# A change to a kernel

A Trainium2 kernel in raw Bass. Each change is traced through the code before it is run; then its result is given, and at the end why.

## The kernel

This version passes the check below.

~~~python
from contextlib import ExitStack
from types import SimpleNamespace
import concourse.bass as bass
from concourse import mybir
ALU = mybir.AluOpType
ACT = mybir.ActivationFunctionType
AX = mybir.AxisListType
F32 = mybir.dt.float32
F32R = mybir.dt.float32r
BF16 = mybir.dt.bfloat16
U32 = mybir.dt.uint32
P = 128
EPS = 1e-5
NEG = -1e30
def wait(eng, sem, value):
    if not (isinstance(value, int) and value <= 0):
        eng.wait_ge(sem, value)
def build(nc, x, noise, ln1_w, ln1_b, ln2_w, ln2_b, Wq, Wk, Wv, Wo, bo, Wr, br, Wn, bn, Wsk, bsk,
          W1, b1, W2, b2, out):
    B, T, C = x.shape
    H, _, HS = Wq.shape
    E, _, HF = W1.shape
    K = 2
    N = B * T
    J = 4
    G = J * P
    NG = N // G
    NB = P // T
    CH = HF // P
    MG = K * N // G + E
    ER = N + G
    RW = 132
    LW = 96
    NL = 2 * E + 1
    FAR = 1 << 24
    SCALE = float(C) ** -0.5
    assert C == P and HS == 32 and T == 32 and H * HS == C and NG % 2 == 0 and MG % 2 == 0
    xt = x.rearrange("b t c -> (b t) c").rearrange("(n p) c -> p n c", p=P)
    noise_t = noise.rearrange("b t e -> (b t) e").rearrange("(n p) e -> p n e", p=P)
    out_t = out.rearrange("b t c -> (b t) c").rearrange("(n p) c -> p n c", p=P)
    rows = nc.dram_tensor("expert_rows", [E * ER + E * G, RW], F32, kind="Internal").ap()
    results = nc.dram_tensor("expert_results", [K * N, C], F32, kind="Internal").ap()
    results_t = results.rearrange("(k n p) c -> p k n c", k=K, p=P)
    wsplit = nc.dram_tensor("split_weights", [E * P, 4 * HF], F32, kind="Internal").ap()
    biases = nc.dram_tensor("biases", [E * P, CH + 1], F32, kind="Internal").ap()
    ctx = ExitStack()
    with ctx:
        def sb(name, shape, dt=F32):
            return ctx.enter_context(nc.sbuf_tensor(name, shape, dt))
        def sem(name):
            return ctx.enter_context(nc.semaphore(name))
        ident = sb("ident", [P, P])
        before = sb("before", [P, P], BF16)
        ones = sb("ones", [P, P], BF16)
        zeros = sb("zeros", [P, P])
        causal = sb("causal", [P, T])
        in_batch = sb("in_batch", [P, NB, T])
        expert_no = sb("expert_no", [P, E])
        wq = sb("wq", [C, H, HS])
        wk = sb("wk", [C, H, HS])
        wv = sb("wv", [C, H, HS])
        wo = sb("wo", [C, C])
        wrouter = sb("wrouter", [C, LW])
        brouter = sb("brouter", [P, NL])
        bo_row = sb("bo_row", [P, C])
        norm1 = sb("norm1", [C, 2])
        norm2 = sb("norm2", [C, 2])
        one = sb("one", [P, 1])
        xres = sb("xres", [P, N // P, C])
        noise_sb = sb("noise_sb", [P, N // P, E])
        gates = sb("gates", [P, N // P, K])
        fill = sb("fill", [P, E])
        stats = sb("stats", [P, 2, J, 6])
        moments = sb("moments", [P, 2, J, 2])
        var_eps = sb("var_eps", [P, 2, J])
        log_var = sb("log_var", [P, 2, J])
        rstd0 = sb("rstd0", [P, 2, J])
        newt_a = sb("newt_a", [P, 2, J])
        newt_b = sb("newt_b", [P, 2, J])
        rstd = sb("rstd", [P, 2, J])
        z1 = sb("z1", [P, 2, J, C])
        z2 = sb("z2", [P, 2, J, C])
        hT = sb("hT", [C, G])
        qT = sb("qT", [C, G])
        kT = sb("kT", [C, G])
        v_sb = sb("v_sb", [P, 2, J, C])
        sc = sb("sc", [P, H, J, T])
        sc_m = sb("sc_m", [P, H, J, T])
        smax = sb("smax", [P, H, J])
        probs = sb("probs", [P, H, J, T])
        psum_row = sb("psum_row", [P, H, J])
        prec = sb("prec", [P, H, J])
        pn = sb("pn", [P, H, J, T])
        pT = sb("pT", [P, 2, H, J, T])
        oT = sb("oT", [C, J, NB, T])
        nT = sb("nT", [C, G])
        logit = sb("logit", [P, J, NL])
        nabs = sb("nabs", [P, J, E])
        nexp = sb("nexp", [P, J, E])
        nlog = sb("nlog", [P, J, E])
        spl = sb("spl", [P, J, E])
        nsp = sb("nsp", [P, J, E])
        noisy = sb("noisy", [P, J, E])
        top = sb("top", [P, J, 8])
        top_i = sb("top_i", [P, J, 8], U32)
        top_f = sb("top_f", [P, K, J])
        hot = sb("hot", [P, K, J, E])
        hot_any = sb("hot_any", [P, J, E], BF16)
        gdiff = sb("gdiff", [P, J])
        gexp = sb("gexp", [P, J])
        gden = sb("gden", [P, J])
        gfirst = sb("gfirst", [P, J])
        gsecond = sb("gsecond", [P, J])
        keep = sb("keep", [P, J])
        rowno = sb("rowno", [P, J, E])
        rowhot = sb("rowhot", [P, K * J, E])
        rows_of = sb("rows_of", [P, 2, K * J], U32)
        token = sb("token", [P, K, J])
        pay = sb("pay", [P, 2, K, J, RW])
        blocks_of = sb("blocks_of", [P, E])
        over = sb("over", [P, E, NG])
        steps512 = sb("steps512", [P, NG])
        below = sb("below", [P, E, E])
        ends3 = sb("ends3", [P, E, E])
        ends = sb("ends", [P, E])
        block_no = sb("block_no", [P, MG])
        past = sb("past", [P, MG, E])
        jump = sb("jump", [P, E])
        past_jump = sb("past_jump", [P, MG, E])
        exp_f = sb("exp_f", [P, MG])
        row_f = sb("row_f", [P, MG])
        weights_at = sb("weights_at", [P, MG], U32)
        rows_at = sb("rows_at", [P, MG], U32)
        fill_u = sb("fill_u", [P, E], U32)
        region_no = sb("region_no", [P, E])
        count = sb("count", [P, E])
        row_part = sb("row_part", [P, MG])
        blank = sb("blank", [P, J, RW])
        wraw = sb("wraw", [P, 2 * HF])
        wcut = sb("wcut", [P, 4 * HF], F32R)
        bias_t = sb("bias_t", [P, E, CH + 1])
        wexp = sb("wexp", [P, 2, 4 * HF], F32R)
        bexp = sb("bexp", [P, 2, CH + 1])
        xg = sb("xg", [P, 2, J, RW])
        words = sb("words", [P, 2, J], U32)
        x32 = sb("x32", [C, G])
        xhi = sb("xhi", [C, 2, G], F32R)
        xlo = sb("xlo", [C, 2, G], F32R)
        h32 = sb("h32", [P, 2, G])
        hhi = sb("hhi", [P, CH, G], F32R)
        hlo = sb("hlo", [P, CH, G], F32R)
        yT = sb("yT", [C, G])
        yrow = sb("yrow", [P, 2, J, C])
        yin = pay[:, :, :, :, 0:C]
        half = z1
        fin = z2
        ps = ctx.enter_context(nc.psum_tensor("ps", [P, 8, 512], F32))
        s = SimpleNamespace(**{n: sem(n) for n in (
            "x_in0 x_in1 consts_in biases_in ident_set batch_mask causal_made mask_set pool_consts router_zeroed noise_in "
            "raw_in cut_high cut_low cut_out bias_out blank_set blank_word blank_out pay_zeroed "
            "norm1 norm1_log norm1_r0 norm2 norm2_log norm2_r0 "
            "z1T_made hT_made q_made q_copied k_made k_copied v_made v_copied s_made s_masked s_max s_less exp_made "
            "p_sum p_inv p_norm pT_made o_made oT_made wo_made x1_made bo_added "
            "z2T_made nT_made logits_made route noise_exp noise_log gate_exp rank_made pay_word token_next pay_made "
            "sent0 sent1 "
            "table pads_out "
            "e_in0 e_in1 w_in0 w_in1 words_kept xgT_made x32_made x_hi x_lo h_made h32_made h_hi h_lo y_made yT_made yrow_made yrow_copied "
            "res_out0 res_out1 "
            "f_in0 f_in1 f_half f_made f_out0 f_out1").split()})
        norm_step, norm_log, norm_r0 = [s.norm1, s.norm2], [s.norm1_log, s.norm2_log], [s.norm1_r0, s.norm2_r0]
        x_in, sent, e_in, w_in = ([s.x_in0, s.x_in1], [s.sent0, s.sent1], [s.e_in0, s.e_in1],
                                 [s.w_in0, s.w_in1])
        res_out, f_in, f_out = [s.res_out0, s.res_out1], [s.f_in0, s.f_in1], [s.f_out0, s.f_out1]
        NORM = 7
        ROUTE = 21
        SENT = 16 * K * J
        CONSTS = 16 * 11
        TABLE = 13
        pay_u = pay[:].bitcast(U32)
        blank_u = blank[:].bitcast(U32)
        xg_u = xg[:].bitcast(U32)
        def pair(n, par, per):
            if isinstance(n, int):
                return (n // 2) * per
            return n * (per // 2) - par * (per // 2)
        def tiles(a, n):
            return a[:, bass.ds(n * J, J), :]
        def tile(a, n, j):
            return a[:, bass.ds(n * J + j, 1), :]
        def pipeline(eng, step):
            for t in range(-2, 3):
                step(t, t % 2)
            with eng.Fori(3, NG - 4, 2) as t:
                step(t, 1)
                step(t + 1, 0)
            for t in range(NG - 3, NG + 3):
                step(t, t % 2)
        def apart(eng, *waits):
            known = [(q, v if isinstance(v, int) else eng.to_reg(v)) for q, v in waits]
            if not all(isinstance(v, int) for _, v in known):
                eng.wait_ge(s.pool_consts, 1)
            for q, v in known:
                wait(eng, q, v)
        def live(n):
            return not isinstance(n, int) or 0 <= n < NG
        def upto(n):
            return min(n, NG) if isinstance(n, int) else n
        block = ctx.enter_context(nc.Block())
        @block.sync
        def _(sp):
            def load_x(n, par):
                apart(sp, (s.norm1, (n - 1) * NORM))
                sp.dma_start(tiles(xres, n), xt[:, bass.ds(n * J, J), :]).then_inc(x_in[par], 16)
            load_x(0, 0)
            load_x(1, 1)
            sp.dma_start(norm1[:, 0:1], ln1_w.unsqueeze(1)).then_inc(s.consts_in, 16)
            sp.dma_start(norm1[:, 1:2], ln1_b.unsqueeze(1)).then_inc(s.consts_in, 16)
            sp.dma_start(norm2[:, 0:1], ln2_w.unsqueeze(1)).then_inc(s.consts_in, 16)
            sp.dma_start(norm2[:, 1:2], ln2_b.unsqueeze(1)).then_inc(s.consts_in, 16)
            sp.dma_start(wq[:], Wq.rearrange("h c s -> c h s")).then_inc(s.consts_in, 16)
            sp.dma_start(wk[:], Wk.rearrange("h c s -> c h s")).then_inc(s.consts_in, 16)
            sp.dma_start(wv[:], Wv.rearrange("h c s -> c h s")).then_inc(s.consts_in, 16)
            sp.dma_start(wo[:], Wo).then_inc(s.consts_in, 16)
            sp.wait_ge(s.router_zeroed, 1)
            sp.dma_start(wrouter[:, 0:E], Wr).then_inc(s.consts_in, 16)
            sp.dma_start(wrouter[:, E:2 * E], Wn).then_inc(s.consts_in, 16)
            sp.dma_start(wrouter[:, 2 * E:NL], Wsk).then_inc(s.consts_in, 16)
            sp.dma_start(bo_row[:], bo.partition_broadcast(P)).then_inc(s.biases_in, 16)
            sp.dma_start(brouter[:, 0:E], br.partition_broadcast(P)).then_inc(s.biases_in, 16)
            sp.dma_start(brouter[:, E:2 * E], bn.partition_broadcast(P)).then_inc(s.biases_in, 16)
            sp.dma_start(brouter[:, 2 * E:NL], bsk.partition_broadcast(P)).then_inc(s.biases_in, 16)
            sp.dma_start(noise_sb[:], noise_t).then_inc(s.noise_in, 16)
            with sp.Fori(2, NG - 1, 2) as n:
                load_x(n, 0)
                load_x(n + 1, 1)
            with nc.allow_non_contiguous_dma(reason="a few KB of biases"):
                for e in range(E):
                    sp.dma_start(bias_t[:, e, 0:CH], b1[e].rearrange("(k p) -> p k", p=P)).then_inc(s.biases_in, 16)
                    sp.dma_start(bias_t[:, e, CH:CH + 1], b2[e].unsqueeze(1)).then_inc(s.biases_in, 16)
            sp.wait_ge(s.biases_in, 16 * (4 + 2 * E))
            sp.dma_start(biases.rearrange("(e p) k -> p e k", p=P), bias_t[:]).then_inc(s.bias_out, 16)
            sp.wait_ge(s.blank_word, 1)
            for e in range(E):
                sp.dma_start(rows[E * ER + e * G:E * ER + (e + 1) * G, :].rearrange("(p j) c -> p j c", j=J),
                             blank[:]).then_inc(s.blank_out, 16)
            sp.wait_ge(s.table, TABLE)
            for e in range(E):
                first = sp.value_load(fill_u[0:1, e:e + 1], min_val=0, max_val=E * ER - G)
                sp.dma_start(rows[bass.ds(first, G), :].rearrange("(p j) c -> p j c", j=J),
                             blank[:]).then_inc(s.pads_out, 16)
            sp.wait_ge(s.blank_out, 16 * E)
            sp.wait_ge(s.pads_out, 16 * E)
            sp.wait_ge(s.bias_out, 16)
            sp.wait_ge(s.cut_out, 16 * E)
            for q in sent:
                sp.wait_ge(q, SENT * NG // 2)
            def load_block(i, par):
                row = sp.value_load(rows_at[0:1, bass.ds(i, 1)], min_val=0, max_val=E * ER + (E - 1) * G)
                at = sp.value_load(weights_at[0:1, bass.ds(i, 1)], min_val=0, max_val=(E - 1) * P)
                apart(sp, (s.x32_made, i - 1),
                          (s.words_kept, i - 1))
                sp.dma_start(xg[:, par], rows[bass.ds(row, G), :].rearrange("(p j) c -> p j c", j=J)
                             ).then_inc(e_in[par], 16)
                apart(sp, (s.yT_made, i - 1))
                sp.dma_start(wexp[:, par].bitcast(F32), wsplit[bass.ds(at, P), :]).then_inc(w_in[par], 16)
                sp.dma_start(bexp[:, par], biases[bass.ds(at, P), :]).then_inc(w_in[par], 16)
            load_block(0, 0)
            load_block(1, 1)
            with sp.Fori(2, MG - 1, 2) as i:
                load_block(i, 0)
                load_block(i + 1, 1)
            for q in res_out:
                sp.wait_ge(q, 16 * J * MG // 2)
            def load_results(n, par):
                apart(sp, (s.f_made, n - 1))
                for k in range(K):
                    sp.dma_start(yin[:, par, k], results_t[:, k, bass.ds(n * J, J), :]).then_inc(f_in[par], 16)
            load_results(0, 0)
            load_results(1, 1)
            with sp.Fori(2, NG - 1, 2) as n:
                load_results(n, 0)
                load_results(n + 1, 1)
        @block.tensor
        def _(pe):
            def transposes(to, of, ready):
                for j in range(J):
                    m = nc.tensor.transpose(to[:, j * P:(j + 1) * P], of[:, j], ident[:])
                m.then_inc(ready, 1)
            def step(t, par):
                odd = 1 - par
                n = t
                if live(n):
                    apart(pe, (s.k_copied, n + 1),
                              (s.oT_made, n - 1))
                    for j in range(J):
                        for b in range(NB):
                            for h in range(H):
                                at = slice(j * P + b * T, j * P + (b + 1) * T)
                                m = nc.tensor.matmul(ps[b * T:(b + 1) * T, h, j * T:(j + 1) * T],
                                                     qT[h * HS:(h + 1) * HS, at], kT[h * HS:(h + 1) * HS, at],
                                                     start=True, stop=True,
                                                     tile_position=(h * HS, b * T))
                    m.then_inc(s.s_made, 1)
                n = t + 1
                if live(n):
                    pe.wait_ge(s.norm1, (n + 1) * NORM)
                    wait(pe, s.x1_made, n - 2)
                    transposes(ps[:, 4, :], z1[:, odd], s.z1T_made)
                n = t - 2
                if live(n):
                    pe.wait_ge(s.norm2, (n + 1) * NORM)
                    wait(pe, s.k_copied, upto(n + 3))
                    transposes(ps[:, 6, :], z2[:, par], s.z2T_made)
                n = t + 1
                if live(n):
                    pe.wait_ge(s.hT_made, n + 1)
                    nc.tensor.matmul(ps[:, 4, :], wq[:].rearrange("c h s -> c (h s)"), hT[:],
                                     start=True, stop=True).then_inc(s.q_made, 1)
                    wait(pe, s.nT_made, n - 2)
                    nc.tensor.matmul(ps[:, 6, :], wk[:].rearrange("c h s -> c (h s)"), hT[:],
                                     start=True, stop=True).then_inc(s.k_made, 1)
                n = t - 3
                if live(n):
                    pe.wait_ge(s.route, n * ROUTE + 10)
                    wait(pe, s.route, n * ROUTE)
                    for j in range(J):
                        rank = ps[:, 7, 384 + j * E:384 + (j + 1) * E]
                        nc.tensor.matmul(rank, before[:], hot_any[:, j, :], start=True, stop=(j == 0))
                        for i in range(j):
                            nc.tensor.matmul(rank, ones[:], hot_any[:, i, :], start=False, stop=(i == j - 1))
                    for j in range(J):
                        m = nc.tensor.matmul(ps[:, 7, 416:416 + E], ones[:], hot_any[:, j, :],
                                             start=(j == 0), stop=(j == J - 1))
                    m.then_inc(s.rank_made, 1)
                n = t - 1
                if live(n):
                    apart(pe, (s.pT_made, n + 1),
                              (s.s_masked, upto(n + 2)))
                    for j in range(J):
                        for h in range(H):
                            for b in range(NB):
                                m = nc.tensor.matmul(ps[h * HS:(h + 1) * HS, b, P + j * T:P + (j + 1) * T],
                                                     v_sb[b * T:(b + 1) * T, odd, j, h * HS:(h + 1) * HS],
                                                     pT[b * T:(b + 1) * T, odd, h, j, :], start=True, stop=True,
                                                     tile_position=(b * T, h * HS))
                    m.then_inc(s.o_made, 1)
                n = t + 1
                if live(n):
                    wait(pe, s.v_copied, n)
                    for j in range(J):
                        m = nc.tensor.matmul(ps[:, 5, j * P:(j + 1) * P], hT[:, j * P:(j + 1) * P],
                                             wv[:].rearrange("c h s -> c (h s)"), start=True, stop=True)
                    m.then_inc(s.v_made, 1)
                n = t - 1
                if live(n):
                    pe.wait_ge(s.oT_made, n + 1)
                    wait(pe, s.q_copied, upto(n + 3))
                    for j in range(J):
                        m = nc.tensor.matmul(ps[:, 4, j * P:(j + 1) * P], oT[:, j].rearrange("c b t -> c (b t)"),
                                             wo[:], start=True, stop=True)
                    m.then_inc(s.wo_made, 1)
                n = t - 2
                if live(n):
                    pe.wait_ge(s.nT_made, n + 1)
                    wait(pe, s.route, n * ROUTE)
                    for j in range(J):
                        m = nc.tensor.matmul(ps[:, 7, j * LW:(j + 1) * LW], nT[:, j * P:(j + 1) * P], wrouter[:],
                                             start=True, stop=True)
                    m.then_inc(s.logits_made, 1)
            pe.wait_ge(s.pool_consts, 1)
            pe.wait_ge(s.consts_in, CONSTS)
            pipeline(nc.tensor, step)
            def rows_in(i, par):
                pe.wait_ge(e_in[par], pair(i, par, 16) + 16)
                wait(pe, s.x32_made, i)
                transposes(ps[:, 5, :], xg[:, par, :, 0:C], s.xgT_made)
            def rows_out(i):
                wait(pe, s.yT_made, i + 1)
                wait(pe, s.yrow_copied, i)
                transposes(ps[:, 6, :], yT[:].rearrange("c (j p) -> c j p", j=J), s.yrow_made)
            def experts(i, par, first=False, last=False):
                pe.wait_ge(s.x_lo, i + 1)
                pe.wait_ge(w_in[par], pair(i, par, 32) + 32)
                for c in range(CH):
                    w_hi = wexp[:, par, c * P:(c + 1) * P]
                    w_lo = wexp[:, par, 2 * HF + c * P:2 * HF + (c + 1) * P]
                    wait(pe, s.h32_made, (i - 1) * CH + c + 1)
                    nc.tensor.matmul(ps[:, c, :], w_hi, xhi[:, par], start=True, stop=False)
                    nc.tensor.matmul(ps[:, c, :], w_hi, xlo[:, par], start=False, stop=False)
                    nc.tensor.matmul(ps[:, c, :], w_lo, xhi[:, par], start=False, stop=True).then_inc(s.h_made, 1)
                if not last:
                    rows_in(i + 1, 1 - par)
                if not first:
                    rows_out(i - 1)
                wait(pe, s.yT_made, i)
                for c in range(CH):
                    w_hi = wexp[:, par, HF + c * P:HF + (c + 1) * P]
                    w_lo = wexp[:, par, 3 * HF + c * P:3 * HF + (c + 1) * P]
                    pe.wait_ge(s.h_lo, i * CH + c + 1)
                    nc.tensor.matmul(ps[:, 4, :], w_hi, hhi[:, c], start=(c == 0), stop=False)
                    nc.tensor.matmul(ps[:, 4, :], w_lo, hhi[:, c], start=False, stop=False)
                    m = nc.tensor.matmul(ps[:, 4, :], w_hi, hlo[:, c], start=False, stop=(c == CH - 1))
                m.then_inc(s.y_made, 1)
            pe.wait_ge(s.route, NG * ROUTE)
            pe.wait_ge(s.x1_made, NG)
            pe.wait_ge(s.nT_made, NG)
            rows_in(0, 0)
            experts(0, 0, first=True)
            with nc.tensor.Fori(1, MG - 2, 2) as i:
                experts(i, 1)
                experts(i + 1, 0)
            experts(MG - 1, 1, last=True)
            rows_out(MG - 1)
        @block.scalar
        def _(act):
            def norm_power(w, n):
                act.wait_ge(norm_step[w], n * NORM + 3)
                nc.scalar.activation(log_var[:, w], var_eps[:, w], ACT.Ln).then_inc(norm_log[w], 1)
                act.wait_ge(norm_log[w], n + 1)
                nc.scalar.activation(rstd0[:, w], log_var[:, w], ACT.Exp, scale=-0.5).then_inc(norm_r0[w], 1)
            def step(t, par):
                odd = 1 - par
                n = t + 2
                if live(n):
                    norm_power(0, n)
                n = t - 3
                if live(n):
                    act.wait_ge(s.route, n * ROUTE + 2)
                    nc.scalar.activation(nexp[:], nabs[:], ACT.Exp, scale=-1.0).then_inc(s.noise_exp, 1)
                    act.wait_ge(s.noise_exp, n + 1)
                    nc.scalar.activation(nlog[:], nexp[:], ACT.Ln, bias=one[:]).then_inc(s.noise_log, 1)
                n = t + 1
                if live(n):
                    act.wait_ge(s.z1T_made, n + 1)
                    wait(act, s.v_made, n)
                    nc.scalar.activation(hT[:], ps[:, 4, :], ACT.Identity, bias=norm1[:, 1:2],
                                         scale=norm1[:, 0:1]).then_inc(s.hT_made, 1)
                n = t - 2
                if live(n):
                    act.wait_ge(s.z2T_made, n + 1)
                    wait(act, s.logits_made, n)
                    nc.scalar.activation(nT[:], ps[:, 6, :], ACT.Identity, bias=norm2[:, 1:2],
                                         scale=norm2[:, 0:1]).then_inc(s.nT_made, 1)
                n = t
                if live(n):
                    act.wait_ge(s.s_less, n + 1)
                    wait(act, s.p_norm, n)
                    nc.scalar.activation(probs[:], sc_m[:], ACT.Exp, scale=SCALE).then_inc(s.exp_made, 1)
                n = t - 3
                if live(n):
                    act.wait_ge(s.route, n * ROUTE + 11)
                    nc.scalar.activation(gexp[:], gdiff[:], ACT.Exp).then_inc(s.gate_exp, 1)
                n = t + 1
                if live(n):
                    act.wait_ge(s.q_made, n + 1)
                    wait(act, s.s_made, n)
                    nc.scalar.activation(qT[:], ps[:, 4, :], ACT.Copy).then_inc(s.q_copied, 1)
                    act.wait_ge(s.k_made, n + 1)
                    nc.scalar.activation(kT[:], ps[:, 6, :], ACT.Copy).then_inc(s.k_copied, 1)
                n = t - 1
                if live(n):
                    act.wait_ge(s.o_made, n + 1)
                    wait(act, s.wo_made, n)
                    nc.scalar.activation(oT[:], ps[:, 0:NB, P:2 * P].rearrange("c b (j t) -> c j b t", t=T),
                                         ACT.Copy).then_inc(s.oT_made, 1)
                n = t + 1
                if live(n):
                    act.wait_ge(s.v_made, n + 1)
                    wait(act, s.o_made, n - 1)
                    nc.scalar.activation(v_sb[:, odd].rearrange("p j c -> p (j c)"), ps[:, 5, :],
                                         ACT.Copy).then_inc(s.v_copied, 1)
                n = t - 1
                if live(n):
                    norm_power(1, n)
            act.wait_ge(s.consts_in, CONSTS)
            act.wait_ge(s.pool_consts, 1)
            pipeline(nc.scalar, step)
            def affine_rows(i):
                act.wait_ge(s.xgT_made, i + 1)
                wait(act, s.x_lo, i)
                nc.scalar.activation(x32[:], ps[:, 5, :], ACT.Identity, bias=norm2[:, 1:2],
                                     scale=norm2[:, 0:1]).then_inc(s.x32_made, 1)
            def experts(i, par, last=False):
                for c in range(CH):
                    act.wait_ge(s.h_made, i * CH + c + 1)
                    wait(act, s.h_lo, i * CH + c - 1)
                    nc.scalar.activation(h32[:, c % 2], ps[:, c, :], ACT.Relu,
                                         bias=bexp[:, par, c:c + 1]).then_inc(s.h32_made, 1)
                if not last:
                    affine_rows(i + 1)
                act.wait_ge(s.y_made, i + 1)
                wait(act, s.yrow_made, i)
                nc.scalar.activation(yT[:], ps[:, 4, :], ACT.Identity,
                                     bias=bexp[:, par, CH:CH + 1]).then_inc(s.yT_made, 1)
            affine_rows(0)
            experts(0, 0)
            with nc.scalar.Fori(1, MG - 2, 2) as i:
                experts(i, 1)
                experts(i + 1, 0)
            experts(MG - 1, 1, last=True)
            def store(n, par):
                act.wait_ge(s.f_made, n + 1)
                act.dma_start(out_t[:, bass.ds(n * J, J), :], fin[:, par]).then_inc(f_out[par], 16)
            with nc.scalar.Fori(0, NG - 1, 2) as n:
                store(n, 0)
                store(n + 1, 1)
            for q in f_out:
                act.wait_ge(q, 16 * NG // 2)
        @block.vector
        def _(dve):
            ev = nc.vector
            def norm_stats(w, n):
                for j in range(J):
                    m = ev.bn_stats(stats[:, w, j:j + 1], tile(xres, n, j))
                m.then_inc(norm_step[w], 1)
                apart(dve, (norm_step[w], n * NORM + 1))
                for j in range(J):
                    m = ev.bn_aggr(moments[:, w, j], stats[:, w, j])
                m.then_inc(norm_step[w], 1)
                dve.wait_ge(norm_step[w], n * NORM + 2)
                ev.tensor_scalar(var_eps[:, w], moments[:, w, :, 1], EPS, None, ALU.add).then_inc(norm_step[w], 1)
            def norm_rows(w, n, z):
                dve.wait_ge(norm_r0[w], n + 1)
                ev.tensor_tensor(newt_a[:, w], rstd0[:, w], rstd0[:, w], ALU.mult).then_inc(norm_step[w], 1)
                dve.wait_ge(norm_step[w], n * NORM + 4)
                ev.scalar_tensor_tensor(newt_b[:, w], newt_a[:, w], -0.5, var_eps[:, w], ALU.mult,
                                        ALU.mult).then_inc(norm_step[w], 1)
                dve.wait_ge(norm_step[w], n * NORM + 5)
                ev.scalar_tensor_tensor(rstd[:, w], newt_b[:, w], 1.5, rstd0[:, w], ALU.add,
                                        ALU.mult).then_inc(norm_step[w], 1)
                dve.wait_ge(norm_step[w], n * NORM + 6)
                for j in range(J):
                    m = ev.tensor_scalar(z[:, j:j + 1], tile(xres, n, j), moments[:, w, j, 0:1], rstd[:, w, j:j + 1],
                                         ALU.subtract, ALU.mult)
                m.then_inc(norm_step[w], 1)
            def step(t, par):
                odd = 1 - par
                n = t + 2
                if live(n):
                    apart(dve, (x_in[par], pair(n, par, 16) + 16))
                    norm_stats(0, n)
                n = t - 3
                if live(n):
                    dve.wait_ge(s.logits_made, n + 1)
                    ev.tensor_tensor(logit[:], ps[:, 7, 0:J * LW].rearrange("p (j l) -> p j l", j=J)[:, :, 0:NL],
                                     brouter[:].unsqueeze(1).to_broadcast([P, J, NL]), ALU.add).then_inc(s.route, 1)
                    dve.wait_ge(s.route, n * ROUTE + 1)
                    zn = logit[:, :, E:2 * E]
                    ev.scalar_tensor_tensor(nabs[:], zn, -1.0, zn, ALU.mult, ALU.max).then_inc(s.route, 1)
                n = t + 2
                if live(n):
                    wait(dve, s.z1T_made, n - 1)
                    norm_rows(0, n, z1[:, par])
                n = t - 3
                if live(n):
                    zn = logit[:, :, E:2 * E]
                    dve.wait_ge(s.noise_log, n + 1)
                    ev.scalar_tensor_tensor(spl[:], zn, 0.0, nlog[:], ALU.max, ALU.add).then_inc(s.route, 1)
                    dve.wait_ge(s.route, n * ROUTE + 3)
                    ev.tensor_tensor(nsp[:], spl[:], tiles(noise_sb, n), ALU.mult).then_inc(s.route, 1)
                    dve.wait_ge(s.route, n * ROUTE + 4)
                    ev.tensor_tensor(noisy[:], nsp[:], logit[:, :, 0:E], ALU.add).then_inc(s.route, 1)
                    apart(dve, (s.route, n * ROUTE + 5))
                    for j in range(J):
                        m = ev.max(top[:, j], noisy[:, j])
                    m.then_inc(s.route, 1)
                    apart(dve, (s.route, n * ROUTE + 6))
                    for j in range(J):
                        m = ev.max_index(top_i[:, j], top[:, j], noisy[:, j])
                    m.then_inc(s.route, 1)
                    dve.wait_ge(s.route, n * ROUTE + 7)
                    ev.tensor_copy(top_f[:], top_i[:, :, 0:K].rearrange("p j k -> p k j")).then_inc(s.route, 1)
                    dve.wait_ge(s.route, n * ROUTE + 8)
                    ev.tensor_tensor(hot[:].rearrange("p k j e -> p (k j) e"),
                                     top_f[:].rearrange("p k j -> p (k j)").unsqueeze(2).to_broadcast([P, K * J, E]),
                                     expert_no[:].unsqueeze(1).to_broadcast([P, K * J, E]),
                                     ALU.is_equal).then_inc(s.route, 1)
                    dve.wait_ge(s.route, n * ROUTE + 9)
                    wait(dve, s.rank_made, n)
                    ev.tensor_tensor(hot_any[:], hot[:, 0], hot[:, 1], ALU.add).then_inc(s.route, 1)
                    ev.tensor_tensor(gdiff[:], top[:, :, 1], top[:, :, 0], ALU.subtract).then_inc(s.route, 1)
                n = t
                if live(n):
                    dve.wait_ge(s.s_made, n + 1)
                    ev.tensor_tensor(sc[:], ps[:, 0:H, 0:P].rearrange("p h (j u) -> p h j u", u=T),
                                     causal[:].unsqueeze(1).unsqueeze(1).to_broadcast([P, H, J, T]),
                                     ALU.add).then_inc(s.s_masked, 1)
                    dve.wait_ge(s.s_masked, n + 1)
                    ev.tensor_reduce(smax[:], sc[:], AX.X, ALU.max).then_inc(s.s_max, 1)
                    dve.wait_ge(s.s_max, n + 1)
                    wait(dve, s.exp_made, n)
                    ev.tensor_tensor(sc_m[:], sc[:], smax[:].unsqueeze(3).to_broadcast([P, H, J, T]),
                                     ALU.subtract).then_inc(s.s_less, 1)
                n = t - 3
                if live(n):
                    ev.tensor_scalar(keep[:], logit[:, :, 2 * E], 0.0, None, ALU.is_le).then_inc(s.route, 1)
                    dve.wait_ge(s.gate_exp, n + 1)
                    ev.tensor_scalar(gden[:], gexp[:], 1.0, None, ALU.add).then_inc(s.route, 1)
                    dve.wait_ge(s.route, n * ROUTE + 13)
                    ev.reciprocal(gfirst[:], gden[:]).then_inc(s.route, 1)
                    dve.wait_ge(s.route, n * ROUTE + 14)
                    ev.tensor_tensor(tiles(gates, n)[:, :, 0:1], gfirst[:].unsqueeze(2), keep[:].unsqueeze(2),
                                     ALU.mult).then_inc(s.route, 1)
                    ev.tensor_tensor(gsecond[:], gexp[:], gfirst[:], ALU.mult).then_inc(s.route, 1)
                    dve.wait_ge(s.route, n * ROUTE + 16)
                    ev.tensor_tensor(tiles(gates, n)[:, :, 1:2], gsecond[:].unsqueeze(2), keep[:].unsqueeze(2),
                                     ALU.mult).then_inc(s.route, 1)
                n = t
                if live(n):
                    dve.wait_ge(s.exp_made, n + 1)
                    ev.tensor_reduce(psum_row[:], probs[:], AX.X, ALU.add).then_inc(s.p_sum, 1)
                    dve.wait_ge(s.p_sum, n + 1)
                    ev.reciprocal(prec[:], psum_row[:]).then_inc(s.p_inv, 1)
                    dve.wait_ge(s.p_inv, n + 1)
                    ev.tensor_tensor(pn[:], probs[:], prec[:].unsqueeze(3).to_broadcast([P, H, J, T]),
                                     ALU.mult).then_inc(s.p_norm, 1)
                    dve.wait_ge(s.p_norm, n + 1)
                    wait(dve, s.o_made, n - 1)
                    ev.transpose(pT[:, par].rearrange("p h j t -> p (h j t)"),
                                 pn[:].rearrange("p h j t -> p (h j t)")).then_inc(s.pT_made, 1)
                n = t - 3
                if live(n):
                    dve.wait_ge(s.rank_made, n + 1)
                    ev.tensor_tensor(rowno[:], ps[:, 7, 384:384 + J * E].rearrange("p (j e) -> p j e", e=E),
                                     fill[:].unsqueeze(1).to_broadcast([P, J, E]), ALU.add).then_inc(s.route, 1)
                    dve.wait_ge(s.route, n * ROUTE + 18)
                    for k in range(K):
                        m = ev.tensor_tensor(rowhot[:, k * J:(k + 1) * J], hot[:, k], rowno[:], ALU.mult)
                    m.then_inc(s.route, 1)
                    dve.wait_ge(s.route, n * ROUTE + 19)
                    wait(dve, sent[odd], pair(n, odd, SENT))
                    with nc.allow_low_precision(reason="a sum of row numbers below 2 ** 24"):
                        ev.tensor_reduce(rows_of[:, odd], rowhot[:], AX.X, ALU.add).then_inc(s.route, 1)
                    ev.tensor_tensor(fill[:], fill[:], ps[:, 7, 416:416 + E], ALU.add).then_inc(s.route, 1)
                n = t - 1
                if live(n):
                    dve.wait_ge(s.wo_made, n + 1)
                    dve.wait_ge(s.bo_added, n + 1)
                    ev.tensor_tensor(tiles(xres, n), ps[:, 4, :].rearrange("p (j c) -> p j c", j=J), tiles(xres, n),
                                     ALU.add).then_inc(s.x1_made, 1)
                    apart(dve, (s.x1_made, n + 1))
                    norm_stats(1, n)
                    wait(dve, s.z2T_made, n - 1)
                    wait(dve, s.pay_made, n - 1)
                    norm_rows(1, n, z2[:, odd])
            dve.wait_ge(s.pool_consts, 1)
            ev.tensor_reduce(causal[:], in_batch[:].rearrange("p b u -> p u b"), AX.X, ALU.add).then_inc(s.causal_made, 1)
            dve.wait_ge(s.causal_made, 1)
            dve.wait_ge(s.biases_in, 16 * 4)
            dve.wait_ge(s.noise_in, 16)
            pipeline(nc.vector, step)
            dve.wait_ge(s.route, NG * ROUTE)
            ev.tensor_tensor(count[:], fill[:], region_no[:], ALU.subtract).then_inc(s.table, 1)
            dve.wait_ge(s.table, 1)
            ev.tensor_tensor(over[:], count[:].unsqueeze(2).to_broadcast([P, E, NG]),
                             steps512[:].unsqueeze(1).to_broadcast([P, E, NG]), ALU.is_gt).then_inc(s.table, 1)
            dve.wait_ge(s.table, 2)
            ev.tensor_reduce(blocks_of[:], over[:], AX.X, ALU.add).then_inc(s.table, 1)
            dve.wait_ge(s.table, 3)
            ev.tensor_tensor(ends3[:], below[:], blocks_of[:].unsqueeze(1).to_broadcast([P, E, E]),
                             ALU.mult).then_inc(s.table, 1)
            dve.wait_ge(s.table, 4)
            ev.tensor_reduce(ends[:], ends3[:], AX.X, ALU.add).then_inc(s.table, 1)
            ev.tensor_scalar(jump[:], blocks_of[:], float(-G), float(ER), ALU.mult, ALU.add).then_inc(s.table, 1)
            dve.wait_ge(s.table, 6)
            ev.tensor_tensor(past[:], ends[:].unsqueeze(1).to_broadcast([P, MG, E]),
                             block_no[:].unsqueeze(2).to_broadcast([P, MG, E]), ALU.is_le).then_inc(s.table, 1)
            dve.wait_ge(s.table, 7)
            ev.tensor_tensor(past_jump[:], past[:], jump[:].unsqueeze(1).to_broadcast([P, MG, E]),
                             ALU.mult).then_inc(s.table, 1)
            ev.tensor_reduce(exp_f[:], past[:], AX.X, ALU.add).then_inc(s.table, 1)
            dve.wait_ge(s.table, 9)
            ev.tensor_reduce(row_part[:], past_jump[:], AX.X, ALU.add).then_inc(s.table, 1)
            ev.tensor_scalar(weights_at[:], exp_f[:], float(E - 1), float(P), ALU.min, ALU.mult).then_inc(s.table, 1)
            dve.wait_ge(s.table, 11)
            ev.scalar_tensor_tensor(rows_at[:], block_no[:], float(G), row_part[:], ALU.mult,
                                    ALU.add).then_inc(s.table, 1)
            ev.tensor_copy(fill_u[:], fill[:]).then_inc(s.table, 1)
            def split_rows(i, par):
                dve.wait_ge(s.x32_made, i + 1)
                wait(dve, s.h_made, (i - 1) * CH)
                ev.tensor_copy(xhi[:, par], x32[:]).then_inc(s.x_hi, 1)
                dve.wait_ge(s.x_hi, i + 1)
                ev.tensor_tensor(xlo[:, par], x32[:], xhi[:, par].bitcast(F32), ALU.subtract).then_inc(s.x_lo, 1)
            def copy_rows(i, par):
                dve.wait_ge(s.yrow_made, i + 1)
                wait(dve, res_out[par], pair(i, par, 16 * J))
                ev.tensor_copy(yrow[:, par].rearrange("p j c -> p (j c)"), ps[:, 6, :]).then_inc(s.yrow_copied, 1)
            def experts(i, par, first=False, last=False):
                wait(dve, s.y_made, i)
                for c in range(CH):
                    dve.wait_ge(s.h32_made, i * CH + c + 1)
                    ev.tensor_copy(hhi[:, c], h32[:, c % 2]).then_inc(s.h_hi, 1)
                    dve.wait_ge(s.h_hi, i * CH + c + 1)
                    ev.tensor_tensor(hlo[:, c], h32[:, c % 2], hhi[:, c].bitcast(F32), ALU.subtract).then_inc(s.h_lo, 1)
                    if c == 1:
                        wait(dve, res_out[par], pair(i, par, 16 * J))
                        ev.tensor_copy(words[:, par], xg_u[:, par, :, C]).then_inc(s.words_kept, 1)
                if not last:
                    split_rows(i + 1, 1 - par)
                if not first:
                    copy_rows(i - 1, 1 - par)
            split_rows(0, 0)
            experts(0, 0, first=True)
            with nc.vector.Fori(1, MG - 2, 2) as i:
                experts(i, 1)
                experts(i + 1, 0)
            experts(MG - 1, 1, last=True)
            copy_rows(MG - 1, 1)
            def combine(n, par):
                dve.wait_ge(f_in[par], pair(n, par, 32) + 32)
                for j in range(J):
                    m = ev.scalar_tensor_tensor(half[:, par, j:j + 1], yin[:, par, 0, j:j + 1],
                                                tile(gates, n, j)[:, 0, 0:1], tile(xres, n, j), ALU.mult, ALU.add)
                m.then_inc(s.f_half, 1)
                dve.wait_ge(s.f_half, n + 1)
                wait(dve, f_out[par], pair(n, par, 16))
                for j in range(J):
                    m = ev.scalar_tensor_tensor(fin[:, par, j:j + 1], yin[:, par, 1, j:j + 1],
                                                tile(gates, n, j)[:, 0, 1:2], half[:, par, j:j + 1], ALU.mult, ALU.add)
                m.then_inc(s.f_made, 1)
            combine(0, 0)
            combine(1, 1)
            with nc.vector.Fori(2, NG - 1, 2) as n:
                combine(n, 0)
                combine(n + 1, 1)
        @block.gpsimd
        def _(pool):
            g = nc.gpsimd
            g.memset(wrouter[:], 0.0).then_inc(s.router_zeroed, 1)
            g.memset(ident[:], 0.0).then_inc(s.ident_set, 1)
            g.memset(in_batch[:], 0.0).then_inc(s.mask_set, 1)
            g.memset(before[:], 1.0).then_inc(s.mask_set, 1)
            g.memset(below[:], 1.0).then_inc(s.mask_set, 1)
            g.memset(ones[:], 1.0)
            g.memset(one[:], 1.0)
            g.iota(expert_no[:], [[1, E]], base=0, channel_multiplier=0, allow_small_or_imprecise_dtypes=True)
            g.iota(fill[:], [[ER, E]], base=0, channel_multiplier=0, allow_small_or_imprecise_dtypes=True)
            g.iota(region_no[:], [[ER, E]], base=0, channel_multiplier=0, allow_small_or_imprecise_dtypes=True)
            g.iota(steps512[:], [[G, NG]], base=0, channel_multiplier=0, allow_small_or_imprecise_dtypes=True)
            g.iota(block_no[:], [[1, MG]], base=0, channel_multiplier=0, allow_small_or_imprecise_dtypes=True)
            pool.wait_ge(s.ident_set, 1)
            g.affine_select(ident[:], ident[:], pattern=[[-1, P]], compare_op=ALU.not_equal, fill=1.0, base=0,
                            channel_multiplier=1)
            pool.wait_ge(s.mask_set, 3)
            g.affine_select(in_batch[:], in_batch[:], pattern=[[-T, NB], [-1, T]], compare_op=ALU.is_ge, fill=NEG,
                            base=0, channel_multiplier=1).then_inc(s.batch_mask, 1)
            pool.wait_ge(s.batch_mask, 1)
            g.affine_select(in_batch[:], in_batch[:], pattern=[[-T, NB], [0, T]], compare_op=ALU.is_ge, fill=0.0,
                            base=0, channel_multiplier=1)
            g.affine_select(before[:], before[:], pattern=[[1, P]], compare_op=ALU.is_gt, fill=0.0, base=0,
                            channel_multiplier=-1)
            g.affine_select(below[:], below[:], pattern=[[1, E], [-1, E]], compare_op=ALU.is_ge, fill=0.0, base=0,
                            channel_multiplier=0).then_inc(s.pool_consts, 1)
            g.iota(token[:], [[N, K], [P, J]], base=0, channel_multiplier=1,
                   allow_small_or_imprecise_dtypes=True).then_inc(s.token_next, 1)
            g.memset(pay[:], 0.0).then_inc(s.pay_zeroed, 1)
            g.memset(blank[:], 0.0).then_inc(s.blank_set, 1)
            pool.wait_ge(s.blank_set, 1)
            g.iota(blank_u[:, :, C:C + 1], [[0, J]], base=FAR, channel_multiplier=0).then_inc(s.blank_word, 1)
            def load_raw(e):
                pool.dma_start(wraw[:, 0:HF], W1[e]).then_inc(s.raw_in, 16)
                pool.dma_start(wraw[:, HF:2 * HF].rearrange("p (k c) -> p k c", c=C),
                               W2[e].rearrange("(k p) c -> p k c", p=P)).then_inc(s.raw_in, 16)
            def split_weights(e):
                pool.wait_ge(s.raw_in, 32 * (e + 1))
                wait(pool, s.cut_out, 16 * e)
                g.tensor_copy(wcut[:, 0:2 * HF], wraw[:]).then_inc(s.cut_high, 1)
                pool.wait_ge(s.cut_high, e + 1)
                g.tensor_tensor(wcut[:, 2 * HF:4 * HF], wraw[:], wcut[:, 0:2 * HF].bitcast(F32),
                                ALU.subtract).then_inc(s.cut_low, 1)
                pool.wait_ge(s.cut_low, e + 1)
                pool.dma_start(wsplit[e * P:(e + 1) * P, :], wcut[:].bitcast(F32)).then_inc(s.cut_out, 16)
                if e + 1 < E:
                    load_raw(e + 1)
            def step(t, par):
                odd = 1 - par
                n = t - 2
                if live(n):
                    apart(pool, (s.norm2, (n + 1) * NORM),
                                (sent[par], pair(n, par, SENT)))
                    for k in range(K):
                        g.tensor_copy(pay[:, par, k, :, 0:C], z2[:, par])
                    apart(pool, (s.token_next, n + 1))
                    g.tensor_copy(pay_u[:, par, :, :, C], token[:]).then_inc(s.pay_made, 1)
                    apart(pool, (s.pay_made, n + 1))
                    g.tensor_scalar(token[:], token[:], float(G), None, ALU.add).then_inc(s.token_next, 1)
                n = t + 2
                if live(n):
                    apart(pool, (s.norm1, (n + 1) * NORM))
                    g.tensor_tensor(tiles(xres, n), tiles(xres, n), bo_row[:].unsqueeze(1).to_broadcast([P, J, C]),
                                    ALU.add).then_inc(s.bo_added, 1)
                n = t - 3
                if live(n):
                    apart(pool, (s.route, n * ROUTE + 20),
                                (s.pay_made, n + 1))
                    for k in range(K):
                        for j in range(J):
                            g.indirect_dma_start(rows, bass.IndirectOffsetOnAxis(
                                ap=rows_of[:, odd, k * J + j:k * J + j + 1], axis=0),
                                pay[:, odd, k, j, :], None).then_inc(sent[odd], 16)
                if isinstance(t, int):
                    e = t + 2 if t < NG // 2 else t - (NG - 3) + 5
                    if e < E:
                        split_weights(e)
            pool.wait_ge(s.pay_zeroed, 1)
            pool.wait_ge(s.biases_in, 16 * 4)
            load_raw(0)
            pipeline(nc.gpsimd, step)
            def scatter(i, par):
                apart(pool, (s.yrow_copied, i + 1))
                for j in range(J):
                    g.indirect_dma_start(results, bass.IndirectOffsetOnAxis(ap=words[:, par, j:j + 1], axis=0),
                                         yrow[:, par, j, :], None, bounds_check=K * N - 1,
                                         oob_is_err=False).then_inc(res_out[par], 16)
            with nc.gpsimd.Fori(0, MG - 1, 2) as i:
                scatter(i, 0)
                scatter(i + 1, 1)
_INS = ['r_x', 'r_noise', 'L0_rec_ln1_w', 'L0_rec_ln1_b', 'L0_rec_ln2_w', 'L0_rec_ln2_b', 'L0_rec_Wq', 'L0_rec_Wk',
        'L0_rec_Wv', 'L0_rec_Wo', 'L0_rec_bo', 'L0_rec_Wr', 'L0_rec_br', 'L0_rec_Wn', 'L0_rec_bn', 'L0_rec_Wsk',
        'L0_rec_bsk', 'L0_rec_W1', 'L0_rec_b1', 'L0_rec_W2', 'L0_rec_b2']
def kernel(**inputs):
    import numpy as _np
    import concourse.bacc as _bacc
    from concourse import mybir as _mybir
    from concourse.bass_utils import run_bass_kernel_spmd as _run
    nc = _bacc.Bacc("TRN2", target_bir_lowering=False, num_devices=1)
    arrays, args = {}, []
    for name in _INS:
        a = _np.ascontiguousarray(inputs[name])
        arrays[f"in_{name}"] = a
        args.append(nc.dram_tensor(f"in_{name}", a.shape, _mybir.dt.from_np(a.dtype), kind="ExternalInput").ap())
    out = nc.dram_tensor("out_0", inputs['r_x'].shape, _mybir.dt.float32, kind="ExternalOutput").ap()
    build(nc, *args, out)
    r = _run(nc, [arrays], core_ids=[0])
    return r.results[0]["out_0"]
~~~

## The check

Each version is built for the chip and then run in the instruction-level simulator with its race detector on. The run must end, and the outputs must be finite and agree with the reference within bounds. A version can fail by a data race, a semaphore race, a deadlock, NaN or inf, wrong values, a read of memory that it has not written, or a refusal by the build. The simulator fills memory that was never written with NaN and refuses most reads of bytes that still belong to an earlier tile.

## Change 1, to the kernel above

~~~diff
--- before.py
+++ after.py
@@ -188,9 +188,9 @@
         def tile(a, n, j):
             return a[:, bass.ds(n * J + j, 1), :]
         def pipeline(eng, step):
-            for t in range(-2, 3):
+            for t in range(-2, 5):
                 step(t, t % 2)
-            with eng.Fori(3, NG - 4, 2) as t:
+            with eng.Fori(5, NG - 4, 2) as t:
                 step(t, 1)
                 step(t + 1, 0)
             for t in range(NG - 3, NG + 3):
@@ -406,7 +406,9 @@
             pe.wait_ge(s.nT_made, NG)
             rows_in(0, 0)
             experts(0, 0, first=True)
-            with nc.tensor.Fori(1, MG - 2, 2) as i:
+            experts(1, 1)
+            experts(2, 0)
+            with nc.tensor.Fori(3, MG - 2, 2) as i:
                 experts(i, 1)
                 experts(i + 1, 0)
             experts(MG - 1, 1, last=True)
@@ -702,7 +704,9 @@
                     copy_rows(i - 1, 1 - par)
             split_rows(0, 0)
             experts(0, 0, first=True)
-            with nc.vector.Fori(1, MG - 2, 2) as i:
+            experts(1, 1)
+            experts(2, 0)
+            with nc.vector.Fori(3, MG - 2, 2) as i:
                 experts(i, 1)
                 experts(i + 1, 0)
             experts(MG - 1, 1, last=True)
~~~

### Trace

1. Hunks in order.
   - `pipeline`: the prologue goes from t = -2..2 to t = -2..4, and the register loop starts at 5. Every engine's `step` is affected, because `pipeline` is called on tensor, scalar, vector and gpsimd.
   - Tensor: `experts(1, 1)` and `experts(2, 0)` are peeled and the loop starts at 3. It touches PSUM banks 0-6, `xg`, `wexp`, `h_made`, `y_made`.
   - Vector: the same peel. It touches `xhi`, `xlo`, `hhi`, `hlo`, `words`, `yrow`, `res_out`.

2. Coverage of t. Originally -2..2, then 3..NG-4, then NG-3..NG+2. Now -2..4, then 5..NG-4, then the tail. With NG even, NG-5 is odd, so the trips (5,6) to (NG-5, NG-4) meet the tail for NG of 10 or more. Parity: t = 3 gives `t % 2` = 1 and t = 4 gives 0, as `step(t, 1)` and `step(t + 1, 0)` did. NG is not printed as a number.

3. Do integer and register forms agree at t = 3, 4? `pair(5, 1, 16)` is (5 // 2)*16 = 32, and the register form is 5*8 - 8 = 32. `pair(4, 0, SENT)` is 2*SENT in both. `live` and `upto` now test real bounds. For n = t + 3, `upto` only clips at NG. Waits of tensor, scalar and vector keep their values; these three steps contain nothing else that depends on the type of t.

4. Does anything else depend on t being an int? The gpsimd step does: `if isinstance(t, int): e = t + 2 if t < NG // 2 else t - (NG - 3) + 5`, then `if e < E: split_weights(e)`. E follows from the rank layout: `384 + J * E` must stop at the totals column 416, so 4E = 32 and E = 8.

5. Trips before the change: t = -2..2 gives e = 0..4; t = NG-3, NG-2, NG-1 gives e = 5, 6, 7; later e is 8 or more. Each expert is split once.

6. Trips after it, for NG of 10 or more: t = -2..4 gives e = 0..6. The tail formula is unchanged, so t = NG-3.. gives 5, 6, 7 again. The call sequence is 0,1,2,3,4,5,6,5,6,7. By the formula, for NG = 8, t = 4 is not below 4, so e = 4 - 5 + 5 = 4 follows e = 5, and the tail adds 5, 6, 7; repetition remains.

7. Do the waits tolerate the repeat? After the first split of 6, `load_raw(7)` has been issued, so `raw_in` heads for 256, `cut_high` and `cut_low` are at 7, and `cut_out` heads for 112.
   - Second `split_weights(5)`: `pool.wait_ge(s.raw_in, 32 * (e + 1))` asks 192, already passed. The two DMAs of `load_raw(7)` writing `wraw` need 256, and no other wait on `raw_in` exists. No wait on `raw_in` orders `g.tensor_copy(wcut[:, 0:2 * HF], wraw[:])`, which reads `wraw`, after them.
   - `wait(pool, s.cut_out, 16 * e)` asks 80. The split-of-6 DMA out of `wcut` completes at 112, so this wait does not order the copy's overwrite of `wcut` after that read.
   - `cut_low` asks 6, already 7, so the outgoing DMA does not wait for this call's subtraction writing the low half.

8. Could elapsed time rescue it? Several trips separate t = 4 from t = NG-3, so those first pairs may not overlap in time, yet the waits on `raw_in` and `cut_out` do not order them. The next call has no such gap: the second split of 5 ends by issuing `load_raw(6)` into `wraw` (total 288), and the second split of 6 soon asks only 224 and reads `wraw`. Its `cut_out` request of 96 also ignores the fresh outgoing DMA reading `wcut`. The Trainium skill's DMA page says the ordering a kernel author has is the completion semaphore, at its full count; here that count belongs to earlier transfers.

9. Values too: the second split of 5 would cut `wraw` holding expert 7's weights and store them in rows 5*P of `wsplit`. `cut_out` reaches 160 while sync waits for 128, so that wait alone does not show the last stores to `wsplit` complete. The repeated calls wait only for counts already passed, so they hang nothing here.

10. Peeled experts: `experts(1, 1)` waits `w_in[1]` at 0 + 32 and `rows_in(2, 0)` waits `e_in[0]` at 32; the register forms give the same. MG is even, so 3..MG-2 ends as before. The vector `copy_rows(0, 0)` uses `pair` = 0. These close.

11. Weighing: the repeated `split_weights` reads and rewrites `wraw` and `wcut` with stale counts, certain in every order and met at t = NG-3, well before the wrong weights reach an output. Confusion over which increments meet later waits on `raw_in` and `cut_out` is secondary. The forecast is a data race, with wrong values behind it.

Verdict before the run: it fails with a data race (chance of passing: 3 in 100).

### Result

The version failed with a data race.

~~~text
RaceCondition: Single-core race (core 0)
READ(wcut) without proper synchronization with prior op WRITE(wcut) which is Pool instruction #424, but this READ is only synchronized with Pool instructions through #413.
Prior Instruction I-5446 :  PL TensorCopy wait:S[cut_out]>=80 out=[dt.float32r@wcut_set:[[2048, 128], [1, 1024]]] in=[dt.float32@wraw_set:[[1024, 128], [1, 1024]]]  update:S[cut_high]++1
Current Instruction I-5448 :  PL TensorTensor wait:S[cut_high]>=6 out=[dt.float32r@wcut_set+1024:[[2048, 128], [1, 1024]]] in=[dt.float32@wraw_set:[[1024, 128], [1, 1024]], dt.float32@wcut_set:[[2048, 128], [1, 1024]]] op=AluOpType.subtract  update:S[cut_low]++1
~~~

## Trying a fix

Steps 6 and 7 found the fault. `cut_out` >= 80 and `cut_high` >= 6 in the message are the waits of `split_weights(5)`. On the repeat, `cut_high` has already passed 6, so the subtraction I-5448 does not wait for the copy I-5446.

~~~diff
--- before.py
+++ after.py
@@ -805,5 +805,5 @@
                                 pay[:, odd, k, j, :], None).then_inc(sent[odd], 16)
                 if isinstance(t, int):
-                    e = t + 2 if t < NG // 2 else t - (NG - 3) + 5
+                    e = t + 2 if t < 5 else t - (NG - 3) + 7
                     if e < E:
                         split_weights(e)
~~~

The prologue t = -2..4 gives experts 0..6, and t = NG-3 gives 7; later values are 8 or more and are skipped. Each `raw_in`, `cut_high`, `cut_low` and `cut_out` count belongs to one expert again, and `cut_out` ends at 128. Experts 5 and 6 are split earlier, behind waits on their own transfers only. The remaining risk is a fault in the peeled steps that the race hid. Chance of passing: 94 in 100.

The patched version passed the check.

The patched version passed, so the race is gone with every peel kept; it was not run on a chip. The patch cures the fault by restoring one split per expert and adds no order. The forecast's "behind waits on their own transfers only" is false: `wait(pool, s.cut_out, 16 * e)` waits for the previous expert's store. No run tested a peel alone, and its `cut_out` total of 128 rests on E = 8.

## Why change 1 failed

A wait orders a read after a write only if its count cannot be reached without that write's own increment or one that is ordered after the write; the message bears this out. Before the change each expert was split once, so the cumulative count needed exactly that copy.

No chip run is shown. By the code the values would be wrong there, as step 9 says; whether the named pair alone would misbehave, with both operands on the same partitions, is not settled by the run.

The trace in hindsight. Steps 6 to 8 decided it: repeated splits meet counts already passed. Step 7 put `cut_high` at 7 but followed `raw_in`, `cut_out` and `cut_low`; the reported pair, copy then subtraction through `cut_high`, was not written out.

Step 3 is false twice. "For n = t + 3": the arguments given to `upto` are t + 1 and t + 2. "nothing else that depends on the type of t": `apart` also waits on `pool_consts` for register values; harmless, since those three engines wait on it before `pipeline`.

Step 4 infers E = 8; the layout alone gives at most 8. NG is not printed; a first report at 80 rather than 64 makes 10 or more likely. The `wraw` and outgoing-DMA faults of step 8 and the value fault of step 9 were not reported by a run; the patched version, splitting each expert once, lacks them.

To carry over. When a prologue of unrolled trips grows, check every branch on `isinstance(t, int)` for work keyed to the trip number, and list its calls: a repeated index makes a wait on a cumulative semaphore pass on old increments.
